# A change to a kernel

A Trainium2 kernel in raw Bass. Each change is traced through the code before it is run; then its result is given, and at the end why.

## The inputs

The reference program's inputs, by name, type and shape:

~~~text
L0_attn_a_x: float32 [16, 256, 128]
L0_attn_a_w_in: float32 [384, 128]
L0_attn_a_b_in: float32 [384]
L0_attn_a_w_out: float32 [128, 128]
L0_attn_a_b_out: float32 [128]
L0_attn_b_W_x: float32 [128, 96]
L0_attn_b_W_dt: float32 [64, 128]
L0_attn_b_b_dt: float32 [128]
L0_attn_b_A_log: float32 [128, 16]
L0_attn_b_D: float32 [128]
L0_attn_b_W_out: float32 [128, 128]
L0_attn_b_b_out: float32 [128]
L0_ffn_gate_w: float32 [128, 8]
L0_ffn_w1: float32 [8, 128, 512]
L0_ffn_w2: float32 [8, 512, 128]
~~~

## The kernel

This version passes the check below. Parts that the changes do not touch are left out, as marked.

~~~python
from contextlib import ExitStack
import concourse.bass as bass
# ... lines 3 to 9 stand in the diff
ACT = mybir.ActivationFunctionType
AX = mybir.AxisListType
LN_EPS = 1e-5
SCAN_EPS = 1e-12
class Progress:
    def __init__(self, sem, events):
        self.sem, self.events, self.told = sem, events, 0
    def at(self, event, b):
        return self.sem, b * len(self.events) + (self.events.index(event) + 1)
    def done(self, event):
        assert self.events[self.told % len(self.events)] == event, (event, self.events[self.told % len(self.events)])
        self.told += 1
        return self.sem, 1
def moe_hybrid_kernel(nc, x, wqkT, wvT, b_qk, b_v, woT, b_o, W_x, W_dt, b_dt, A_logT, D_skip, W_out, b_out2,
                      gate_w, w1, w2, out):
    NSEQ, L, D = x.shape
    T = L // P
    H = 16
    DH = D // H
    E, _, FF = w1.shape
    FC = FF // P
    R = W_dt.shape[0]
    N = A_logT.shape[0] // D
    SCALE = float(DH) ** -0.5
    assert D == P and T == 2 and FC == 4 and E == 8 and N == 16
    HALVES = 2 * E
    NSC = 3
    ROUNDS = H
    HG = 4
    LOW_COPY = (2, 1)
    CHUNKS = T * N * D // 512
# ... lines 41 to 43 left out
    with ctx:
        def sb(name, shape, dt=F32):
            return ctx.enter_context(nc.sbuf_tensor(name, shape, dt))
        def bank(name):
            return ctx.enter_context(nc.psum_tensor(name, [P, 512], F32))
        def sem(name):
            return ctx.enter_context(nc.semaphore(name))
        ident = sb("ident", [P, P])
# ... lines 52 to 57 stand in the diff
        ln_eps = sb("ln_eps", [P, 1])
        scan_eps = sb("scan_eps", [P, 1])
# ... lines 60 to 65 left out
        bo_s = sb("bo_s", [P, P])
# ... lines 67 to 69 left out
        Abc = sb("Abc", [P, N * D])
        D_s = sb("D_s", [P, P])
        wout_s = sb("wout_s", [P, P])
        bout_s = sb("bout_s", [P, P])
        gate_s = sb("gate_s", [P, E])
        w1_h = sb("w1_h", [P, E * FF], F32R)
        w1_l = sb("w1_l", [P, E * FF], F32R)
        w2_h = sb("w2_h", [P, E * FC * P], F32R)
        w2_l = sb("w2_l", [P, E * FC * P], F32R)
        xin = sb("xin", [P, T, P])
        x1 = sb("x1", [P, T, P])
        x2 = sb("x2", [P, T, P])
        x3 = sb("x3", [P, T, P])
# ... lines 83 to 89 left out
        qk = sb("qk", [P, HG, 2, L], F32R)
        v_s = sb("v_s", [P, T, P])
        nmx = sb("nmx", [P, T, H])
# ... lines 93 to 100 stand in the diff
        s_rs = sb("s_rs", [P, T])
        u_s = sb("u_s", [P, T, P])
# ... lines 103 to 119 stand in the diff
        p_rs = sb("p_rs", [P, T])
        p_xn = sb("p_xn", [P, T, P])
        p_xnT = sb("p_xnT", [P, L])
# ... lines 123 to 134 left out
        xsT_h = sb("xsT_h", [P, E, L], F32R)
        xsT_l = sb("xsT_l", [P, E, L], F32R)
# ... lines 137 to 150 stand in the diff
        rounds = range(ROUNDS)
# ... lines 152 to 168 left out
        attn_dve = Progress(sem("attn_dve"), ["st0", "stats0", "stats1", "xn0", "xn"] + in_halves("qk", "v", "max")
                            + ["rz", "attsum", "o", "x1"])
        attn_act = Progress(sem("attn_act"), ["ln", "rstd", "xnT"] + in_halves("qk", None, "exp", 1) + ["oT"])
# ... lines 172 to 183 stand in the diff
                                                           "diff", "sum", "rec", "w", "hot", "hotw", "comb"]
                                    + [f"xs{r}" for r in range(E // 2)])
            prep_act[ly] = Progress(sem(f"prep{ly}_act"), ["ln", "rstd", "xnT", "texp"] + [f"xs{r}" for r in range(E // 2)])
            prep_pe[ly] = Progress(sem(f"prep{ly}_pe"), ["xnT", "lg"] + [f"xs{r}" for r in range(E // 2)])
# ... lines 188 to 194 left out
        def has(b):
            return not isinstance(b, int) or 0 <= b < NSEQ
        def wait_latest(eng, *uses):
            for progress, event, b in uses:
                if has(b):
                    eng.wait_ge(*progress.at(event, b))
# ... lines 201 to 207 stand in the diff
                phase2(i)
# ... lines 209 to 214 left out
        last_round = [max(r for r in rounds if r % NSC == n) for n in range(NSC)]
        last_chunk = [max(k for k in chunks if k % NSC == n) for n in range(NSC)]
        def round_bank(r):
# ... lines 218 to 223 stand in the diff
        @block.sync
# ... lines 225 to 231 stand in the diff
                sp.dma_start(out_v[b], xo[:]).then_inc(s_out, 16)
            load_x(0)
            for dst, src in ((wqk_s, wqkT), (wv_s, wvT), (bqk_s, b_qk), (wo_s, woT)):
                sp.dma_start(dst[:], src).then_inc(w_attn, 16)
# ... lines 236 to 244 stand in the diff
            def phase2(i):
                if not isinstance(i, int) or i + 1 < NSEQ:
# ... lines 247 to 258 left out
        W_SCAN = 16 * 7
        @block.gpsimd
        def _(pool):
# ... lines 262 to 274 left out
            pool.affine_select(out=ident[:], in_=ident[:], compare_op=ALU.not_equal, fill=1.0, base=0,
                               pattern=[[-1, P]], channel_multiplier=1).then_inc(c_pool, 1)
            pool.affine_select(out=upto[:], in_=upto[:], compare_op=ALU.is_ge, fill=0.0, base=0,
                               pattern=[[1, P]], channel_multiplier=-1).then_inc(c_pool, 1)
            pool.affine_select(out=after[:], in_=after[:], compare_op=ALU.is_gt, fill=0.0, base=0,
# ... lines 280 to 306 stand in the diff
                    if ly == 2:
                        wait_latest(pool, (prep_pe[1], f"xs{E // 2 - 1}", b + 1), (prep_pe[2], f"xs{E // 2 - 1}", b - 1))
                    else:
                        wait_latest(pool, (prep_pe[2], f"xs{E // 2 - 1}", b - 2), (prep_pe[1], f"xs{E // 2 - 1}", b - 1))
                pool.tensor_tensor(xs[:, c], p_xn[:, c].unsqueeze(1).broadcast_to([P, E, P]),
                                   comb[:, c].unsqueeze(2).broadcast_to([P, E, P]),
                                   ALU.mult).then_inc(*prep_pool[ly].done(f"xs{c}"))
            def phase1(i):
# ... lines 315 to 347 stand in the diff
                act.wait_ge(*progress.at("ln", b))
                act.activation(rs[:], lv[:], ACT.Exp, scale=-0.5).then_inc(*progress.done("rstd"))
# ... lines 350 to 352 left out
            def attn_qk(b, g):
# ... lines 354 to 356 left out
                for n in range(2):
                    last = act.activation(qk[:, g, n, :], qk_bank(g)[:, n * L:(n + 1) * L], ACT.Identity, bias=bqk_m[:, g, n:n + 1],
                                          scale=copy_rows[:, LOW_COPY[n]:LOW_COPY[n] + 1])
                last.then_inc(*attn_act.done(f"qk{g}"))
# ... lines 361 to 367 stand in the diff
                act.wait_ge(*attn_pe.at("oT", b))
                act.activation(a_xnT[:], ma[:, 0:L], ACT.Copy).then_inc(*attn_act.done("oT"))
# ... lines 370 to 377 left out
            def scan_softplus(b):
# ... lines 379 to 381 left out
                act.activation(dneg[:], dneg[:], ACT.Ln, bias=ones[:, 0:1]).then_inc(*scan_act.done("log"))
            def scan_R(b):
                act.wait_ge(*scan_pe.at("R", b))
# ... lines 385 to 409 stand in the diff
            def prep_xnT(ly, b):
                act.wait_ge(*prep_pe[ly].at("xnT", b))
                act.activation(p_xnT[:], mp[:, 0:L], ACT.Copy).then_inc(*prep_act[ly].done("xnT"))
# ... lines 413 to 415 left out
            def prep_xsT(ly, b, r):
                act.wait_ge(*prep_pe[ly].at(f"xs{r}", b))
                wait_latest(act, *((exp_pe[l], f"h{2 * r + 1}1", n) for l, n in previous_pass(ly, b)))
                act.activation(xsT_h[:, 2 * r:2 * r + 2, :], round_bank(r)[:].rearrange("p (e t) -> p e t", e=2),
                               ACT.Copy).then_inc(*prep_act[ly].done(f"xs{r}"))
# ... lines 421 to 427 left out
            def phase1(i):
                for half in range(HALVES + 1):
# ... lines 430 to 443 left out
                    if half == 7 and has(i - 2):
                        rstd(prep_act[2], prep_dve[2], i - 2, p_mv, p_lv, p_rs)
                    if half == 8 and has(i - 2):
# ... lines 447 to 466 stand in the diff
                    if half == 3 and has(i - 1):
# ... lines 468 to 488 stand in the diff
            run(act, phase1, phase2)
        @block.vector
        def _(dve):
# ... lines 492 to 495 left out
            dve.tensor_scalar(wqk_s[:, :, 0, :], wqk_s[:, :, 0, :], SCALE, None, ALU.mult).then_inc(c_dve, 1)
            dve.tensor_scalar(bqk_s[:, :, 0], bqk_s[:, :, 0], SCALE, None, ALU.mult).then_inc(c_dve, 1)
            dve.wait_ge(c_dve, 3)
# ... lines 499 to 512 stand in the diff
                dve.wait_ge(*progress.at("st0", b))
                dve.memset(tick[:], 0.0)
                dve.bn_aggr(mv[:, 0, :], st[:, 0, :]).then_inc(*progress.done("stats0"))
# ... lines 516 to 541 left out
            def attn_out(b):
# ... lines 543 to 547 left out
                dve.tensor_tensor(v_s[:].rearrange("p c (h d) -> p (c h) d", d=DH), v_s[:].rearrange("p c (h d) -> p (c h) d", d=DH),
                                  attsum[:].rearrange("p c h -> p (c h)").unsqueeze(2).broadcast_to([P, T * H, DH]),
                                  ALU.mult).then_inc(*attn_dve.done("o"))
            def attn_add(b):
# ... lines 552 to 558 stand in the diff
                stats(scan_dve, b, x2, s_st, s_mv)
            def scan_norm(b):
# ... lines 561 to 609 stand in the diff
                dve.wait_ge(*(attn_dve.at("x1", b) if ly == 1 else scan_dve.at("x3", b)))
# ... lines 611 to 659 left out
            def prep_low(ly, b, r):
                dve.wait_ge(*prep_act[ly].at(f"xs{r}", b))
                e = slice(2 * r, 2 * r + 2)
                dve.tensor_tensor(xsT_l[:, e, :], round_bank(r)[:].rearrange("p (e t) -> p e t", e=2),
                                  xsT_h[:, e, :].bitcast(F32), ALU.subtract).then_inc(*prep_dve[ly].done(f"xs{r}"))
# ... lines 665 to 670 left out
            def phase1(i):
                for half in range(HALVES + 1):
                    if half % 2 == 1 and has(i - 1):
                        hidden(1, i - 1, half // 2, 1)
                    if half == 0 and isinstance(i, int) and i == 0:
                        attn_stats(0)
# ... lines 677 to 693 stand in the diff
                    if half == 7 and has(i - 2):
# ... lines 695 to 699 left out
                    if has(i):
                        for r in attn_rounds(half):
# ... lines 702 to 709 stand in the diff
                for half in range(HALVES + 1):
                    if half % 2 == 1 and has(i - 2):
                        hidden(2, i - 2, half // 2, 1)
                    if half == 1:
                        if has(i - 1):
                            fin_add(1, i - 1)
# ... lines 716 to 729 stand in the diff
                    if half == 7 and has(i):
# ... lines 731 to 746 stand in the diff
        @block.tensor
# ... lines 748 to 753 stand in the diff
                for c in range(T):
                    last = pe.transpose(dst[:, c * P:(c + 1) * P], src[:, c, :], ident[:])
                last.then_inc(*progress.done(event))
            def token_products(dst, srcT, w, progress, event):
                for c in range(T):
                    last = pe.matmul(dst[:, c * P:(c + 1) * P], srcT[:, c * P:(c + 1) * P], w[:], start=True, stop=True)
# ... lines 760 to 812 left out
            def scan_R(b):
                pe.wait_ge(*scan_dve.at("delta", b))
                pe.matmul(ma[:, 0:P], after[:], delta[:, 0, :], start=True, stop=False)
                pe.matmul(ma[:, 0:P], ones[:], delta[:, 1, :], start=False, stop=True)
# ... lines 817 to 834 stand in the diff
                token_products(mp, uT, wout_s, scan_pe, "out")
# ... lines 836 to 843 left out
            def prep_xsT(ly, b, r):
                if r == 0:
                    pe.wait_ge(*prep_dve[ly].at("lg", b))
                    pe.wait_ge(*prep_pool[ly].at("xs1", b))
                elif r == 1 and ly == 2:
                    wait_latest(pe, (attn_dve, "v", b + 2), (scan_act, "R", b))
                elif r == 1:
                    wait_latest(pe, (scan_act, "R", b - 1), (attn_act, "oT", b))
                else:
                    pe.wait_ge(*prep_dve[ly].at(f"xs{r - 2}", b))
                for e in range(2):
                    for c in range(T):
                        o = (e * T + c) * P
                        last = pe.transpose(round_bank(r)[:, o:o + P], xs[:, c, 2 * r + e, :], ident[:])
                last.then_inc(*prep_pe[ly].done(f"xs{r}"))
            def fin_t(ly, b):
# ... lines 860 to 865 left out
                for c in range(T):
# ... lines 867 to 872 stand in the diff
                    if e:
# ... lines 874 to 876 left out
                    for k in range(2):
                        f = slice(e * FF + (2 * w + k) * P, e * FF + (2 * w + k + 1) * P)
                        for wt, xt in ((w1_h, xsT_h), (w1_l, xsT_h), (w1_h, xsT_l)):
                            last = pe.matmul(hb[w][:, k * L:(k + 1) * L], wt[:, f], xt[:, e, :], start=(wt is w1_h and xt is xsT_h),
# ... lines 881 to 886 stand in the diff
                    for k in range(FC):
# ... lines 888 to 890 left out
                        last = pe.matmul(acc[:, 0:L], wt[:, f], ht[:, e % 2, k, :], start=(e == 0 and k == 0 and ready is exp_act and wt is w2_h),
# ... lines 892 to 894 left out
            def experts(ly, b, half):
                if half % 2 == 0:
                    expert_up(ly, b, half // 2)
# ... lines 898 to 908 stand in the diff
                        attn_xnT(i)
# ... lines 910 to 917 left out
                    if half == 8 and has(i - 2):
# ... lines 919 to 926 stand in the diff
                    if has(i - 1):
                        experts(1, i - 1, half)
                if has(i - 1):
                    expert_down(1, i - 1, E - 1)
                if has(i - 2):
                    prep_xsT(2, i - 2, E // 2 - 1)
            def phase2(i):
# ... lines 934 to 942 stand in the diff
                    if half == 4 and has(i - 1):
# ... lines 944 to 961 stand in the diff
                    prep_xsT(1, i, E // 2 - 1)
# ... lines 963 to 965 left out
def kernel(**inputs):
# ... lines 967 to 971 left out
    D = a["L0_attn_a_x"].shape[-1]
    H = 16
# ... lines 974 to 1004 left out
~~~

## The check

Each version is built for the chip and then run in the instruction-level simulator with its race detector on. The run must end, and the outputs must be finite and agree with the reference within bounds. A version can fail by a data race, a semaphore race, a deadlock, NaN or inf, wrong values, a read of memory that it has not written, or a refusal by the build. The simulator fills memory that was never written with NaN and refuses most reads of bytes that still belong to an earlier tile.

## Change 1, to the kernel above

~~~diff
--- before.py
+++ after.py
@@ -3,7 +3,6 @@
 from concourse import mybir
 P = 128
 F32 = mybir.dt.float32
-BF16 = mybir.dt.bfloat16
 F32R = mybir.dt.float32r
 U32 = mybir.dt.uint32
 ALU = mybir.AluOpType
@@ -52,6 +51,8 @@
         upto = sb("upto", [P, P])
         after = sb("after", [P, P])
         ones = sb("ones", [P, P])
+        upto_r = sb("upto_r", [P, P], F32R)
+        ones_r = sb("ones_r", [P, P], F32R)
         iota8 = sb("iota8", [P, E])
         tick = sb("tick", [P, 1])
         copy_rows = sb("copy_rows", [P, 4])
@@ -93,8 +94,6 @@
         Z = sb("Z", [P, T, H])
         rz = sb("rz", [P, T, H])
         attsum = sb("attsum", [P, T, H])
-        probs = sb("probs", [P, NSC, T, L], BF16)
-        xb1 = sb("xb1", [P, T, P])
         s_st = sb("s_st", [P, T, 6])
         s_mv = sb("s_mv", [P, T, 2])
         s_lv = sb("s_lv", [P, T])
@@ -103,17 +102,17 @@
         uT = sb("uT", [P, L])
         dlrT = sb("dlrT", [R, L])
         bc = sb("bc", [P, T, 2 * N])
-        dpre = sb("dpre", [P, T, P])
         dneg = sb("dneg", [P, T, P])
         delta = sb("delta", [P, T, P])
         du = sb("du", [P, T, P])
         Rs = sb("Rs", [P, T, P])
-        Ea = sb("Ea", [P, T, N * D])
-        rr = sb("rr", [P, T, N * D])
-        Pb = sb("Pb", [P, T, N * D])
+        SLOTS, REC_SLOTS = 4, 5
+        rings = sb("rings", [P, SLOTS + REC_SLOTS, 4 * D])
+        P_h = sb("P_h", [P, T, N * D], F32R)
+        P_l = sb("P_l", [P, T, N * D], F32R)
+        ysum = sb("ysum", [P, 4 * D])
         y_s = sb("y_s", [P, T, P])
         uD = sb("uD", [P, T, P])
-        xb2 = sb("xb2", [P, T, P])
         p_st = sb("p_st", [P, T, 6])
         p_mv = sb("p_mv", [P, T, 2])
         p_lv = sb("p_lv", [P, T])
@@ -137,14 +136,14 @@
         hid_h = sb("hid_h", [P, 2, FC, L], F32R)
         hid_l = sb("hid_l", [P, 2, FC, L], F32R)
         accT = sb("accT", [P, L])
-        w1_s = rr[:].rearrange("p c n -> p (c n)")
-        w2_s = Pb[:].rearrange("p c n -> p (c n)")
         hb = [bank("h_bank0"), bank("h_bank1")]
         acc = bank("acc_bank")
         sc = [bank(f"sc_bank{n}") for n in range(NSC)]
         ma = bank("mix_bank")
         mp = bank("prep_bank")
-        w_attn, w_scan, w_gate, w_w1, w_w2 = (sem(f"w_{n}") for n in ("attn", "scan", "gate", "w1", "w2"))
+        w_attn, w_scan, w_gate = (sem(f"w_{n}") for n in ("attn", "scan", "gate"))
+        w_loaded = [sem(f"w_loaded{e}") for e in range(E)]
+        w_high, w_low = sem("w_high"), sem("w_low")
         c_pool, c_dve, c_act = sem("const_pool"), sem("const_dve"), sem("const_act")
         s_xin = sem("xin_loaded")
         s_out = sem("out_stored")
@@ -172,12 +171,19 @@
         attn_pe = Progress(sem("attn_pe"), ["xnT"] + in_halves("qk", "v", "score") + ["oT", "out"])
         attn_pool = Progress(sem("attn_pool"), ["xb"])
         chunks = range(CHUNKS)
-        scan_dve = Progress(sem("scan_dve"), ["st0", "stats0", "stats1", "u0", "u", "dpre", "dneg", "delta", "du", "P0", "P1", "P2", "X0", "P3",
-                                              "X1", "P4", "X2", "P5", "X3", "P6", "X4", "y0", "P7", "X5", "X6", "X7", "y", "yD", "x3"])
-        scan_act = Progress(sem("scan_act"), ["ln", "rstd", "uT", "dlr", "bc", "exp", "log", "R", "E0"]
-                            + [f"{w}{k - (w != 'E')}" for k in range(1, CHUNKS) for w in "ELr"] + [f"L{CHUNKS - 1}", f"r{CHUNKS - 1}", "yT"])
+        scan_dve = Progress(sem("scan_dve"), ["st0", "stats0", "stats1", "u0", "u", "dpre", "dneg", "delta", "du", "P0", "P1", "P2",
+                                              "P3", "X0", "P4", "X1", "P5", "X2", "P6", "X3", "P7", "X4", "X5", "X6", "X7",
+                                              "x3"])
+        scan_act = Progress(sem("scan_act"), ["ln", "rstd", "uT", "dlr", "bc", "exp", "log", "R", "E0", "L0", "r0"]
+                            + [e for k in range(1, CHUNKS) for e in (f"E{k}", f"L{k}", f"h{k - 1}", f"r{k}")] + [f"h{CHUNKS - 1}", "yT"])
         scan_pe = Progress(sem("scan_pe"), ["uT", "xdbl", "dpre", "R"] + [f"S{k}" for k in chunks] + ["yT", "out"])
-        scan_pool = Progress(sem("scan_pool"), [f"arg{k}" for k in chunks] + ["uD", "xb"])
+        pool_order = ([("arg", k) for k in range(SLOTS)] + [("low", 0), ("arg", 4), ("low", 1), ("arg", 5), ("low", 2), ("arg", 6),
+                       ("low", 3), ("arg", 7), ("add", 1), ("low", 4), ("add", 2), ("low", 5), ("add", 3)],
+                      [("low", 6), ("low", 7), ("add", 5), ("add", 6), ("add", 7)])
+        tile_end = ("half", "y")
+        scan_pool = Progress(sem("scan_pool"), ["uD", "xb"] + [e for w, k in pool_order[0] + pool_order[1] for e in
+                                                               [f"{w}{k}"] + ([f"{n}{k // 4}" for n in tile_end] if w == "add" and k % 4 == 3 else [])]
+                             + ["yD"])
         prep_dve, prep_act, prep_pe, prep_pool, exp_pe, exp_act, exp_dve, fin_pe, fin_act, fin_dve = ({} for _ in range(10))
         for ly in (1, 2):
             prep_dve[ly] = Progress(sem(f"prep{ly}_dve"), ["st0", "stats0", "stats1", "xn0", "xn", "lg", "top0", "top1", "topi",
@@ -201,7 +207,7 @@
                     return
         def previous_pass(ly, b):
             return ((2, b - 2), (1, b - 1)) if ly == 1 else ((1, b + 1), (2, b - 1))
-        PREP_ROUNDS = {13: 0, 14: 1, 15: 2, 16: 3}
+        PREP_ROUNDS = {1: {10: 0, 11: 1, 12: 2, 16: 3}, 2: {13: 0, 14: 1, 15: 2, 16: 3}}
         def run(eng, phase1, phase2):
             def step(i):
                 phase1(i)
@@ -218,6 +224,10 @@
             return (mp, ma)[r % 2]
         def qk_bank(g):
             return (ma, mp)[g % 2]
+        def exp_slot(k):
+            return rings[:, k % SLOTS]
+        def rec_slot(k):
+            return rings[:, SLOTS + k % REC_SLOTS]
         def quarter(k):
             return k // 4, slice((k % 4) * 512, (k % 4 + 1) * 512), range((k % 4) * 4, (k % 4) * 4 + 4)
         block = ctx.enter_context(nc.Block())
@@ -225,7 +235,7 @@
         def _(sp):
             def load_x(b):
                 if not isinstance(b, int) or b > 0:
-                    sp.wait_ge(*attn_pool.at("xb", b - 1))
+                    sp.wait_ge(*attn_dve.at("x1", b - 1))
                 sp.dma_start(xin[:], x_v[b]).then_inc(s_xin, 16)
             def store(b):
                 sp.wait_ge(*fin_dve[2].at("x", b))
@@ -236,9 +246,12 @@
             for dst, src in ((bv_s, b_v), (bo_s, b_o)):
                 sp.dma_start(dst[:], src.partition_broadcast(P)).then_inc(w_attn, 16)
             sp.dma_start(gate_s[:], gate_w).then_inc(w_gate, 16)
-            sp.dma_start(w1_s.rearrange("p (e f) -> p e f", e=E), w1.rearrange("e d f -> d e f")).then_inc(w_w1, 16)
-            sp.dma_start(w2_s.rearrange("p (e k d) -> p e k d", e=E, k=FC),
-                         w2.rearrange("e (k f) d -> f e k d", f=P)).then_inc(w_w2, 16)
+            for e in range(E):
+                sp.dma_start(rings[:, e], w1[e]).then_inc(w_loaded[e], 16)
+            for e in range(E):
+                sp.wait_ge(w_low, e + 1)
+                sp.dma_start(rings[:, e].rearrange("p (k d) -> p k d", k=FC),
+                             w2[e].rearrange("(k f) d -> f k d", f=P)).then_inc(w_loaded[e], 16)
             def phase1(i):
                 if has(i - 3):
                     store(i - 3)
@@ -280,27 +293,62 @@
                                pattern=[[-1, P]], channel_multiplier=1).then_inc(c_pool, 1)
             pool.wait_ge(w_attn, W_ATTN)
             pool.wait_ge(w_scan, W_SCAN)
+            def split(w, e):
+                n, dst, high = ((0, w1_l, w1_h), (1, w2_l, w2_h))[w - 1]
+                pool.wait_ge(w_high, n * E + e + 1)
+                f = slice(e * FF, (e + 1) * FF)
+                pool.tensor_tensor(dst[:, f], rings[:, e], high[:, f].bitcast(F32), ALU.subtract).then_inc(w_low, 1)
             def attn_residual(b):
                 pool.wait_ge(s_xin, 16 * (b + 1))
-                wait_latest(pool, (attn_dve, "x1", b - 1))
                 pool.wait_ge(*attn_dve.at("xn", b))
-                pool.tensor_tensor(xb1[:], xin[:], bo_s[:].unsqueeze(1).broadcast_to([P, T, P]),
+                pool.tensor_tensor(xin[:], xin[:], bo_s[:].unsqueeze(1).broadcast_to([P, T, P]),
                                    ALU.add).then_inc(*attn_pool.done("xb"))
             def scan_exponents(b, k):
                 c, s, _ = quarter(k)
                 if k == 0:
                     pool.wait_ge(*scan_act.at("R", b))
-                    pool.wait_ge(c_dve, 6)
-                    wait_latest(pool, (scan_dve, "y", b - 1))
-                pool.tensor_tensor(Ea[:, c, s].rearrange("p (n d) -> p n d", d=D), Rs[:, c].unsqueeze(1).broadcast_to([P, 4, D]),
+                if k < SLOTS:
+                    wait_latest(pool, (scan_pool, f"low{k + SLOTS}", b - 1))
+                else:
+                    pool.wait_ge(*scan_pool.at(f"low{k - SLOTS}", b))
+                pool.tensor_tensor(exp_slot(k).rearrange("p (n d) -> p n d", d=D), Rs[:, c].unsqueeze(1).broadcast_to([P, 4, D]),
                                    Abc[:, s].rearrange("p (n d) -> p n d", d=D), ALU.mult).then_inc(*scan_pool.done(f"arg{k}"))
+            def scan_low(b, k):
+                c, s, _ = quarter(k)
+                pool.wait_ge(*scan_act.at(f"h{k}", b))
+                pool.tensor_tensor(P_l[:, c, s], exp_slot(k), P_h[:, c, s].bitcast(F32), ALU.subtract).then_inc(*scan_pool.done(f"low{k}"))
+            def scan_sum(b, k):
+                c = k // 4
+                pool.wait_ge(*scan_dve.at(f"X{k}", b))
+                if k % 4 == 1:
+                    if c:
+                        pool.wait_ge(*scan_pool.at("y0", b))
+                    else:
+                        wait_latest(pool, (scan_pool, "y1", b - 1))
+                    pool.tensor_tensor(ysum[:], rec_slot(k - 1), rec_slot(k), ALU.add).then_inc(*scan_pool.done(f"add{k}"))
+                    return
+                pool.wait_ge(*scan_pool.at(f"add{k - 1}", b))
+                pool.tensor_tensor(ysum[:], ysum[:], rec_slot(k), ALU.add).then_inc(*scan_pool.done(f"add{k}"))
+                if k % 4 == 3:
+                    pool.wait_ge(*scan_pool.at(f"add{k}", b))
+                    pool.tensor_tensor(ysum[:, 0:2 * D], ysum[:, 0:2 * D], ysum[:, 2 * D:4 * D],
+                                       ALU.add).then_inc(*scan_pool.done(f"half{c}"))
+                    pool.wait_ge(*scan_pool.at(f"half{c}", b))
+                    wait_latest(pool, (scan_pe, "yT", b - 1))
+                    pool.tensor_tensor(y_s[:, c], ysum[:, 0:D], ysum[:, D:2 * D], ALU.add).then_inc(*scan_pool.done(f"y{c}"))
+            def scan_order(b, part):
+                for what, k in pool_order[part]:
+                    {"arg": scan_exponents, "low": scan_low, "add": scan_sum}[what](b, k)
             def scan_rest(b):
                 pool.wait_ge(*scan_dve.at("u", b))
-                wait_latest(pool, (scan_dve, "x3", b - 1))
+                wait_latest(pool, (scan_pool, "yD", b - 1))
                 pool.tensor_tensor(uD[:], u_s[:], D_s[:].unsqueeze(1).broadcast_to([P, T, P]),
                                    ALU.mult).then_inc(*scan_pool.done("uD"))
-                pool.tensor_tensor(xb2[:], x2[:], bout_s[:].unsqueeze(1).broadcast_to([P, T, P]),
+                pool.tensor_tensor(x2[:], x2[:], bout_s[:].unsqueeze(1).broadcast_to([P, T, P]),
                                    ALU.add).then_inc(*scan_pool.done("xb"))
+            def scan_skip(b):
+                pool.wait_ge(*scan_pool.at("y1", b))
+                pool.tensor_tensor(y_s[:], y_s[:], uD[:], ALU.add).then_inc(*scan_pool.done("yD"))
             def prep_scale(ly, b, c):
                 pool.wait_ge(*prep_dve[ly].at("comb", b))
                 if c == 0:
@@ -315,33 +363,38 @@
                 if has(i):
                     attn_residual(i)
                 if has(i - 2):
+                    scan_order(i - 2, 1)
+                    scan_skip(i - 2)
                     prep_scale(2, i - 2, 0)
                     prep_scale(2, i - 2, 1)
+                if isinstance(i, int) and i == 0:
+                    for e in range(E):
+                        split(1, e)
+                    pool.wait_ge(c_act, 1)
+                    pool.tensor_scalar(Abc[:], Abc[:], -1.0, None, ALU.mult).then_inc(c_pool, 1)
+                    pool.wait_ge(c_pool, 6 + E + 4)
             def phase2(i):
                 if has(i - 1):
-                    for k in range(3):
-                        scan_exponents(i - 1, k)
+                    scan_rest(i - 1)
                 if has(i):
                     prep_scale(1, i, 0)
+                    prep_scale(1, i, 1)
+                if isinstance(i, int) and i == 0:
+                    for e in range(E):
+                        split(2, e)
                 if has(i - 1):
-                    scan_exponents(i - 1, 3)
-                if has(i):
-                    prep_scale(1, i, 1)
-                if has(i - 1):
-                    for k in range(4, CHUNKS):
-                        scan_exponents(i - 1, k)
-                    scan_rest(i - 1)
+                    scan_order(i - 1, 0)
             run(pool, phase1, phase2)
         @block.scalar
         def _(act):
             act.preload_act_table_set("natural_log_exp_and_others")
             act.wait_ge(c_pool, 6 + E + 3)
-            act.wait_ge(w_scan, W_SCAN)
-            act.activation(Abc[:], Abc[:], ACT.Exp).then_inc(c_act, 1)
-            act.wait_ge(w_w1, 16)
-            act.activation(w1_h[:], w1_s, ACT.Copy).then_inc(c_act, 1)
-            act.wait_ge(w_w2, 16)
-            act.activation(w2_h[:], w2_s, ACT.Copy).then_inc(c_act, 1)
+            act.activation(upto_r[:], upto[:], ACT.Copy)
+            act.activation(ones_r[:], ones[:], ACT.Copy)
+            def split(w, e):
+                n, dst = ((0, w1_h), (1, w2_h))[w - 1]
+                act.wait_ge(w_loaded[e], 16 * (n + 1))
+                act.activation(dst[:, e * FF:(e + 1) * FF], rings[:, e], ACT.Copy).then_inc(w_high, 1)
             def rstd(progress, dve, b, mv, lv, rs):
                 act.wait_ge(*dve.at("stats1", b))
                 act.activation(lv[:], mv[:, :, 1], ACT.Ln, bias=ln_eps[:]).then_inc(*progress.done("ln"))
@@ -361,7 +414,7 @@
             def attn_exp(b, r):
                 act.wait_ge(*attn_dve.at(f"max{r}", b))
                 for c in range(T):
-                    last = act.activation(probs[:, r % NSC, c], sc[r % NSC][:, c * L:(c + 1) * L], ACT.Exp, bias=nmx[:, c, r:r + 1],
+                    last = act.activation(sc[r % NSC][:, c * L:(c + 1) * L], sc[r % NSC][:, c * L:(c + 1) * L], ACT.Exp, bias=nmx[:, c, r:r + 1],
                                           accum_out=Z[:, c, r:r + 1])
                 last.then_inc(*attn_act.done(f"exp{r}"))
             def attn_oT(b):
@@ -385,25 +438,33 @@
                 act.activation(Rs[:], ma[:, 0:T * P].rearrange("p (c d) -> p c d", c=T),
                                ACT.Copy).then_inc(*scan_act.done("R"))
             def scan_E(b, k):
+                act.wait_ge(*scan_pool.at(f"arg{k}", b))
+                act.activation(exp_slot(k), exp_slot(k), ACT.Exp).then_inc(*scan_act.done(f"E{k}"))
+            def scan_L(b, k):
+                act.wait_ge(*scan_act.at(f"E{k}", b))
+                if k >= REC_SLOTS:
+                    last = k - REC_SLOTS
+                    act.wait_ge(*scan_pool.at(f"add{last + (last % 4 == 0)}", b))
+                elif k == 0:
+                    wait_latest(act, (scan_pool, "y1", b - 1))
+                act.activation(rec_slot(k), exp_slot(k), ACT.Ln, bias=scan_eps[:]).then_inc(*scan_act.done(f"L{k}"))
+            def scan_r(b, k):
+                act.wait_ge(*scan_act.at(f"L{k}", b))
+                act.activation(rec_slot(k), rec_slot(k), ACT.Exp, scale=-1.0).then_inc(*scan_act.done(f"r{k}"))
+            def scan_high(b, k):
                 c, s, _ = quarter(k)
-                act.wait_ge(*scan_pool.at(f"arg{k}", b))
-                act.activation(Ea[:, c, s], Ea[:, c, s], ACT.Exp).then_inc(*scan_act.done(f"E{k}"))
-            def scan_L(b, k):
-                c, s, _ = quarter(k)
-                act.wait_ge(*scan_act.at(f"E{k}", b))
+                act.wait_ge(*scan_dve.at(f"P{k}", b))
                 if k == 0:
-                    wait_latest(act, (scan_dve, f"X{CHUNKS - 1}", b - 1))
-                act.activation(rr[:, c, s], Ea[:, c, s], ACT.Ln, bias=scan_eps[:]).then_inc(*scan_act.done(f"L{k}"))
-            def scan_r(b, k):
-                c, s, _ = quarter(k)
-                act.wait_ge(*scan_act.at(f"L{k}", b))
-                act.activation(rr[:, c, s], rr[:, c, s], ACT.Exp, scale=-1.0).then_inc(*scan_act.done(f"r{k}"))
+                    wait_latest(act, (scan_pe, f"S{CHUNKS - 1}", b - 1))
+                act.activation(P_h[:, c, s], exp_slot(k), ACT.Copy).then_inc(*scan_act.done(f"h{k}"))
             def scan_exps(b, k):
                 if k < CHUNKS:
                     scan_E(b, k)
+                    scan_L(b, k)
                 if k > 0:
-                    scan_L(b, k - 1)
-                    scan_r(b, k - 1)
+                    scan_high(b, k - 1)
+                if k < CHUNKS:
+                    scan_r(b, k)
             def scan_yT(b):
                 act.wait_ge(*scan_pe.at("yT", b))
                 act.activation(uT[:], mp[:, 0:L], ACT.Copy).then_inc(*scan_act.done("yT"))
@@ -447,20 +508,28 @@
                         prep_xnT(2, i - 2)
                     if half == 10 and has(i - 2):
                         prep_texp(2, i - 2)
-                    if half in PREP_ROUNDS and has(i - 2):
-                        prep_xsT(2, i - 2, PREP_ROUNDS[half])
+                    if half in PREP_ROUNDS[2] and has(i - 2):
+                        prep_xsT(2, i - 2, PREP_ROUNDS[2][half])
                     if has(i):
                         for r in attn_rounds(half - 1):
                             attn_exp(i, r)
+                    if isinstance(i, int) and i == 0 and half < E:
+                        split(1, half)
                     if half % 2 == 0 and half < HALVES and has(i - 1):
                         hidden(1, i - 1, half // 2, 0)
             def phase2(i):
                 for half in range(HALVES + 1):
+                    if isinstance(i, int) and i == 0:
+                        if half == 0:
+                            act.wait_ge(w_scan, W_SCAN)
+                            act.activation(Abc[:], Abc[:], ACT.Exp).then_inc(c_act, 1)
+                        if half >= HALVES - E and half < HALVES:
+                            split(2, half - (HALVES - E))
                     if half % 2 == 1 and has(i - 2):
                         hidden(2, i - 2, half // 2, 1)
                     if half == 0 and has(i - 1):
                         fin_acc(1, i - 1)
-                    if half == 0 and has(i):
+                    if half == 1 and has(i):
                         attn_oT(i)
                     if half == 2 and has(i - 1):
                         rstd(scan_act, scan_dve, i - 1, s_mv, s_lv, s_rs)
@@ -468,21 +537,21 @@
                         scan_uT(i - 1)
                     if half == 4 and has(i - 1):
                         scan_xdbl(i - 1)
-                    if half == 3 and has(i):
+                    if half == 4 and has(i):
                         rstd(prep_act[1], prep_dve[1], i, p_mv, p_lv, p_rs)
-                    if half == 4 and has(i):
+                    if half == 5 and has(i):
                         prep_xnT(1, i)
                     if half == 6 and has(i - 1):
                         scan_softplus(i - 1)
-                    if half == 6 and has(i):
+                    if half == 7 and has(i):
                         prep_texp(1, i)
-                    if half == 8 and has(i - 1):
+                    if half == 9 and has(i - 1):
                         scan_R(i - 1)
-                    if half in PREP_ROUNDS and has(i):
-                        prep_xsT(1, i, PREP_ROUNDS[half])
+                    if half in PREP_ROUNDS[1] and has(i):
+                        prep_xsT(1, i, PREP_ROUNDS[1][half])
                     if 9 <= half < HALVES and has(i - 1):
                         scan_exps(i - 1, half - 9)
-                    if half == 15 and has(i + 1):
+                    if half == 8 and has(i + 1):
                         rstd(attn_act, attn_dve, i + 1, a_mv, a_lv, a_rs)
                     if half % 2 == 0 and half < HALVES and has(i - 2):
                         hidden(2, i - 2, half // 2, 0)
@@ -499,14 +568,7 @@
             for n in range(2):
                 r = LOW_COPY[n]
                 dve.tensor_scalar(bqk_m[:, :, n], bqk_s[:, :, n], copy_rows[:, r:r + 1], None, ALU.mult).then_inc(c_dve, 1)
-            dve.wait_ge(c_act, 1)
-            dve.tensor_scalar(Abc[:], Abc[:], -1.0, None, ALU.mult).then_inc(c_dve, 1)
-            dve.wait_ge(c_dve, 6)
             dve.wait_ge(w_scan, W_SCAN)
-            dve.wait_ge(c_act, 2)
-            dve.tensor_tensor(w1_l[:], w1_s, w1_h[:].bitcast(F32), ALU.subtract).then_inc(c_dve, 1)
-            dve.wait_ge(c_act, 3)
-            dve.tensor_tensor(w2_l[:], w2_s, w2_h[:].bitcast(F32), ALU.subtract).then_inc(c_dve, 1)
             def stats(progress, b, src, st, mv):
                 dve.bn_stats(st[:, 0, :], src[:, 0, :])
                 dve.bn_stats(st[:, 1, :], src[:, 1, :]).then_inc(*progress.done("st0"))
@@ -552,7 +614,7 @@
                 dve.wait_ge(*attn_pe.at("out", b))
                 wait_latest(dve, (fin_dve[1], "x", b - 1))
                 dve.wait_ge(*attn_pool.at("xb", b))
-                dve.tensor_tensor(x1[:], mp[:, 0:T * P].rearrange("p (c d) -> p c d", c=T), xb1[:],
+                dve.tensor_tensor(x1[:], mp[:, 0:T * P].rearrange("p (c d) -> p c d", c=T), xin[:],
                                   ALU.add).then_inc(*attn_dve.done("x1"))
             def scan_stats(b):
                 dve.wait_ge(*fin_dve[1].at("x", b))
@@ -561,49 +623,40 @@
                 normalise(scan_dve, scan_act, b, x2, s_mv, s_rs, u_s, ("u0", "u"))
             def scan_dpre(b):
                 dve.wait_ge(*scan_pe.at("dpre", b))
-                dve.tensor_tensor(dpre[:], ma[:, 0:T * P].rearrange("p (c d) -> p c d", c=T),
+                dve.tensor_tensor(delta[:], ma[:, 0:T * P].rearrange("p (c d) -> p c d", c=T),
                                   bdt_s[:].unsqueeze(1).broadcast_to([P, T, P]), ALU.add).then_inc(*scan_dve.done("dpre"))
                 dve.wait_ge(*scan_dve.at("dpre", b))
-                dve.scalar_tensor_tensor(out=dneg[:], in0=dpre[:], scalar=-1.0, in1=dpre[:], op0=ALU.mult,
+                dve.scalar_tensor_tensor(out=dneg[:], in0=delta[:], scalar=-1.0, in1=delta[:], op0=ALU.mult,
                                          op1=ALU.min).then_inc(*scan_dve.done("dneg"))
             def scan_delta(b):
                 dve.wait_ge(*scan_act.at("log", b))
-                dve.scalar_tensor_tensor(out=delta[:], in0=dpre[:], scalar=0.0, in1=dneg[:], op0=ALU.max,
+                dve.scalar_tensor_tensor(out=delta[:], in0=delta[:], scalar=0.0, in1=dneg[:], op0=ALU.max,
                                          op1=ALU.add).then_inc(*scan_dve.done("delta"))
                 dve.wait_ge(*scan_dve.at("delta", b))
                 dve.tensor_tensor(du[:], delta[:], u_s[:], ALU.mult).then_inc(*scan_dve.done("du"))
             def scan_inputs(b, k):
                 c, _, states = quarter(k)
-                dve.wait_ge(*scan_act.at(f"E{k}", b))
+                dve.wait_ge(*scan_act.at(f"L{k}", b))
                 if k == 0:
                     dve.wait_ge(*scan_dve.at("du", b))
                 for n in states:
-                    s = slice(n * D, (n + 1) * D)
-                    last = dve.scalar_tensor_tensor(out=Pb[:, c, s], in0=Ea[:, c, s], scalar=bc[:, c, n:n + 1],
-                                                    in1=du[:, c, :], op0=ALU.mult, op1=ALU.mult)
+                    e = exp_slot(k)[:, (n % 4) * D:(n % 4 + 1) * D]
+                    last = dve.scalar_tensor_tensor(out=e, in0=e, scalar=bc[:, c, n:n + 1], in1=du[:, c, :], op0=ALU.mult, op1=ALU.mult)
                 last.then_inc(*scan_dve.done(f"P{k}"))
             def scan_weigh(b, k):
                 c, _, states = quarter(k)
                 dve.wait_ge(*scan_pe.at(f"S{k}", b))
                 dve.wait_ge(*scan_act.at(f"r{k}", b))
                 for n in states:
-                    s = slice(n * D, (n + 1) * D)
-                    last = dve.scalar_tensor_tensor(out=Ea[:, c, s], in0=sc[k % NSC][:, (n % 4) * D:(n % 4 + 1) * D],
-                                                    scalar=bc[:, c, N + n:N + n + 1], in1=rr[:, c, s], op0=ALU.mult, op1=ALU.mult)
+                    s = slice((n % 4) * D, (n % 4 + 1) * D)
+                    last = dve.scalar_tensor_tensor(out=rec_slot(k)[:, s], in0=sc[k % NSC][:, s], scalar=bc[:, c, N + n:N + n + 1],
+                                                    in1=rec_slot(k)[:, s], op0=ALU.mult, op1=ALU.mult)
                 last.then_inc(*scan_dve.done(f"X{k}"))
-            def scan_y(b, c):
-                dve.wait_ge(*scan_dve.at(f"X{4 * c + 3}", b))
-                dve.tensor_reduce(y_s[:, c, :], Ea[:, c].rearrange("p (n d) -> p d n", n=N), AX.X,
-                                  ALU.add).then_inc(*scan_dve.done("y" if c else "y0"))
-            def scan_skip(b):
-                dve.wait_ge(*scan_pool.at("uD", b))
-                dve.wait_ge(*scan_dve.at("y", b))
-                dve.tensor_tensor(y_s[:], y_s[:], uD[:], ALU.add).then_inc(*scan_dve.done("yD"))
             def scan_add(b):
                 dve.wait_ge(*scan_pe.at("out", b))
                 wait_latest(dve, (fin_dve[2], "x", b - 1))
                 dve.wait_ge(*scan_pool.at("xb", b))
-                dve.tensor_tensor(x3[:], mp[:, 0:T * P].rearrange("p (c d) -> p c d", c=T), xb2[:],
+                dve.tensor_tensor(x3[:], mp[:, 0:T * P].rearrange("p (c d) -> p c d", c=T), x2[:],
                                   ALU.add).then_inc(*scan_dve.done("x3"))
             def prep_stats(ly, b):
                 src = x1 if ly == 1 else x3
@@ -677,17 +730,14 @@
                         attn_norm(0)
                     if half == 0 and has(i - 2):
                         scan_inputs(i - 2, 7)
-                    if half < 3 and has(i - 2):
-                        scan_weigh(i - 2, 5 + half)
+                    if half < 4 and has(i - 2):
+                        scan_weigh(i - 2, 4 + half)
                     if half == 1 and has(i - 3):
                         fin_add(2, i - 3)
                     if half in GROUP_HALVES and has(i):
                         attn_qk(i, half - 1)
                     if half == V_HALF and has(i):
                         attn_v(i)
-                    if half == 3 and has(i - 2):
-                        scan_y(i - 2, 1)
-                        scan_skip(i - 2)
                     if half == 6 and has(i - 2):
                         scan_add(i - 2)
                         prep_stats(2, i - 2)
@@ -702,8 +752,8 @@
                             attn_max(i, r)
                     if half % 2 == 0 and half < HALVES and has(i - 1):
                         hidden(1, i - 1, half // 2, 0)
-                    if half in PREP_ROUNDS and has(i - 2):
-                        prep_low(2, i - 2, PREP_ROUNDS[half])
+                    if half in PREP_ROUNDS[2] and has(i - 2):
+                        prep_low(2, i - 2, PREP_ROUNDS[2][half])
                     if half == HALVES and has(i):
                         attn_out(i)
             def phase2(i):
@@ -716,14 +766,14 @@
                             scan_stats(i - 1)
                     if half == 2 and has(i - 1):
                         scan_norm(i - 1)
-                    if half == 2 and has(i):
+                    if half == 3 and has(i):
                         attn_add(i)
                         prep_stats(1, i)
-                    if half == 3 and has(i):
+                    if half == 4 and has(i):
                         prep_norm(1, i)
                     if half == 5 and has(i - 1):
                         scan_dpre(i - 1)
-                    if half == 5 and has(i):
+                    if half == 6 and has(i):
                         prep_top(1, i)
                     if half == 7 and has(i - 1):
                         scan_delta(i - 1)
@@ -731,16 +781,14 @@
                         prep_weights(1, i)
                     if 9 <= half < HALVES and has(i - 1):
                         scan_inputs(i - 1, half - 9)
-                    if half in PREP_ROUNDS and has(i):
-                        prep_low(1, i, PREP_ROUNDS[half])
-                    if half == 14 and has(i + 1):
+                    if half in PREP_ROUNDS[1] and has(i):
+                        prep_low(1, i, PREP_ROUNDS[1][half])
+                    if half == 7 and has(i + 1):
                         attn_stats(i + 1)
-                    if half == HALVES and has(i + 1):
+                    if half == 8 and has(i + 1):
                         attn_norm(i + 1)
-                    if 11 <= half < HALVES and has(i - 1):
-                        scan_weigh(i - 1, half - 11)
-                    if half == 15 and has(i - 1):
-                        scan_y(i - 1, 0)
+                    if 12 <= half < HALVES and has(i - 1):
+                        scan_weigh(i - 1, half - 12)
                     if half % 2 == 0 and half < HALVES and has(i - 2):
                         hidden(2, i - 2, half // 2, 0)
             run(dve, phase1, phase2)
@@ -748,6 +796,7 @@
         def _(pe):
             pe.wait_ge(c_pool, 6 + E + 3)
             pe.wait_ge(w_attn, W_ATTN)
+            pe.wait_ge(c_dve, 5)
             pe.wait_ge(w_scan, W_SCAN)
             pe.wait_ge(w_gate, 16)
             def transposes(dst, src, progress, event):
@@ -817,18 +866,21 @@
                 pe.matmul(ma[:, P:2 * P], after[:], delta[:, 1, :], start=True, stop=True).then_inc(*scan_pe.done("R"))
             def scan_sums(b, k):
                 c, s, _ = quarter(k)
-                pe.wait_ge(*scan_dve.at(f"P{k}", b))
+                pe.wait_ge(*scan_pool.at(f"low{k}", b))
                 if k >= NSC:
                     pe.wait_ge(*scan_dve.at(f"X{k - NSC}", b))
                 else:
                     wait_latest(pe, (attn_act, f"exp{last_round[k]}", b + 1), (scan_dve, f"X{last_chunk[k]}", b - 1))
+                products = [(upto_r, P_h[:, c, s]), (upto_r, P_l[:, c, s])]
                 if c == 1:
-                    pe.matmul(sc[k % NSC][:], ones[:], Pb[:, 0, s], start=True, stop=False)
-                pe.matmul(sc[k % NSC][:], upto[:], Pb[:, c, s], start=(c == 0), stop=True).then_inc(*scan_pe.done(f"S{k}"))
+                    products += [(ones_r, P_h[:, 0, s]), (ones_r, P_l[:, 0, s])]
+                for n, (w, v) in enumerate(products):
+                    last = pe.matmul(sc[k % NSC][:], w[:], v, start=(n == 0), stop=(n == len(products) - 1))
+                last.then_inc(*scan_pe.done(f"S{k}"))
             def scan_yT(b):
                 wait_latest(pe, (attn_dve, f"qk{HG - 1}", b + 2), (fin_dve[2], "x", b - 1),
                             (prep_dve[1], f"xs{E // 2 - 2}", b + 1))
-                pe.wait_ge(*scan_dve.at("yD", b))
+                pe.wait_ge(*scan_pool.at("yD", b))
                 transposes(mp, y_s, scan_pe, "yT")
             def scan_proj(b):
                 pe.wait_ge(*scan_act.at("yT", b))
@@ -867,6 +919,8 @@
                     last = pe.transpose(mp[:, c * P:(c + 1) * P], accT[:, c * P:(c + 1) * P], ident[:])
                 last.then_inc(*fin_pe[ly].done("t"))
             def expert_up(ly, b, e):
+                if ly == 1 and isinstance(b, int) and b == 0:
+                    pe.wait_ge(w_low, e + 1)
                 if e % 2 == 0:
                     pe.wait_ge(*prep_dve[ly].at(f"xs{e // 2}", b))
                 for w in range(2):
@@ -881,6 +935,8 @@
                                              stop=(xt is xsT_l))
                     last.then_inc(*exp_pe[ly].done(f"h{e}{w}"))
             def expert_down(ly, b, e):
+                if ly == 1 and isinstance(b, int) and b == 0:
+                    pe.wait_ge(w_low, E + e + 1)
                 if e == 0:
                     wait_latest(pe, *((fin_act[l], "acc", n) for l, n in previous_pass(ly, b)))
                 for ready, wt, ht in ((exp_act, w2_h, hid_h), (exp_act, w2_l, hid_h), (exp_dve, w2_h, hid_l)):
@@ -898,11 +954,9 @@
                 elif half > 1:
                     expert_down(ly, b, half // 2 - 1)
             def phase1(i):
-                if isinstance(i, int) and i == 1:
-                    pe.wait_ge(c_dve, 8)
                 for half in range(HALVES):
-                    if half < 2 and has(i - 2):
-                        scan_sums(i - 2, 6 + half)
+                    if half < 3 and has(i - 2):
+                        scan_sums(i - 2, 5 + half)
                     if half == 1 and has(i - 3):
                         fin_t(2, i - 3)
                     if half == 0 and has(i):
@@ -919,8 +973,8 @@
                         prep_xnT(2, i - 2)
                     if half == 9 and has(i - 2):
                         prep_logits(2, i - 2)
-                    if half in PREP_ROUNDS and has(i - 2):
-                        prep_xsT(2, i - 2, PREP_ROUNDS[half])
+                    if half in PREP_ROUNDS[2] and has(i - 2):
+                        prep_xsT(2, i - 2, PREP_ROUNDS[2][half])
                     if has(i):
                         for r in attn_rounds(half):
                             attn_score(i, r)
@@ -934,9 +988,9 @@
                 for half in range(HALVES):
                     if half == 1 and has(i - 1):
                         fin_t(1, i - 1)
-                    if half == 0 and has(i):
+                    if half == 1 and has(i):
                         attn_oT(i)
-                    if half == 2 and has(i):
+                    if half == 3 and has(i):
                         attn_proj(i)
                     if half == 3 and has(i - 1):
                         scan_uT(i - 1)
@@ -944,18 +998,18 @@
                         scan_xdbl(i - 1)
                     if half == 5 and has(i - 1):
                         scan_dpre(i - 1)
-                    if half == 4 and has(i):
+                    if half == 5 and has(i):
                         prep_xnT(1, i)
-                    if half == 5 and has(i):
+                    if half == 6 and has(i):
                         prep_logits(1, i)
+                    if half in PREP_ROUNDS[1] and has(i):
+                        prep_xsT(1, i, PREP_ROUNDS[1][half])
+                    if half >= 11 and has(i - 1):
+                        scan_sums(i - 1, half - 11)
+                    if has(i - 2):
+                        experts(2, i - 2, half)
                     if half == 8 and has(i - 1):
                         scan_R(i - 1)
-                    if half in PREP_ROUNDS and has(i):
-                        prep_xsT(1, i, PREP_ROUNDS[half])
-                    if half >= 10 and has(i - 1):
-                        scan_sums(i - 1, half - 10)
-                    if has(i - 2):
-                        experts(2, i - 2, half)
                 if has(i - 2):
                     expert_down(2, i - 2, E - 1)
                 if has(i):
~~~

### Trace

1. Hunks in order.
   - Names and buffers: `BF16`, `probs`, `xb1`, `dpre`, `Ea`, `rr`, `Pb`, `xb2` go. `upto_r`, `ones_r`, `rings` (9 slots of 512), `P_h`, `P_l`, `ysum` come.
   - Semaphores: `w_loaded[e]`, `w_high`, `w_low` replace `w_w1`, `w_w2`; `scan_*` event lists and `pool_order` change; `PREP_ROUNDS` is split per layer.
   - SP: `load_x` waits `x1`; w1 and w2 stream through `rings[0..7]`.
   - Pool: weight low parts, in-place `xin` and `x2`, exponents in slots, `scan_low`, `scan_sum`, `scan_skip`, negation of `Abc`.
   - ACT: weight high parts, `attn_exp` in place in `sc`, `scan_L`, `scan_r`, `scan_high`, moved halves.
   - DVE: `delta` holds dpre, P and X in place, the y work goes, moved halves.
   - PE: `c_dve` 5, F32R products, `w_low` waits, moved halves.

2. Space. Removed bytes per partition: 3072 + 1024 + 1024 + 3·16384 + 1024 = 55296. Added: 1024 + 18432 + 32768 + 2048 = 54272. Usage shrinks by 1024.

3. Weight streaming. ACT `split(1,e)` waits `w_loaded[e]` 16, writes `w1_h` and increments `w_high`. Pool waits `w_high` e+1, writes `w1_l` and increments `w_low`. SP waits `w_low` e+1 before w2 lands in `rings[:, e]`, so both readers of w1 are finished. ACT then waits 32 on a semaphore whose first 16 was already consumed. Each DMA in flight has its own semaphore, as the Trainium skill's DMA page asks. For w2, pool waits 9..16. PE waits `e + 1` and `E + e + 1`; pool's wait on `w_high` carries the high parts along.

4. Startup cycle? Pool phase1(0) waits `c_act` 1, which ACT gives in phase2(0), half 0. Before that ACT needs attention 0 and the w1 and `w_scan` loads, and the DVE and PE work of attention 0 does not need pool beyond the constants and the `w_scan` loads, which pool issues ahead of this wait. `attn_residual(0)` precedes the wait and needs `xn`(0), made at DVE half 0. `prep_scale(1,0,·)` comes later on pool and its readers come later too. ACT's `split(2,·)` at halves 8..15 needs `w_low` 1..8, finished in phase1(0). No cycle. Abc: ACT Exp, `c_act`, pool multiply, then `pool.wait_ge(c_pool, 6 + E + 4)`, ahead of arg0.

5. Are `upto_r` and `ones_r` safe without an increment? ACT writes them before all its weight splits, and its queue is strict FIFO. PE first reads `upto_r` at S0, after `low0`, after ACT's `h0`, and `ones_r` at S4. Many later ACT increments stand between. `pe.wait_ge(c_dve, 5)` covers the scaled weights and `bqk_m`: after 3, two loop increments make 5.

6. Event order, which `done` asserts.
   - DVE: P0 at half 9, P1, P2, then P3 and X0 at 12, P4 X1, P5 X2, P6 X3 at 15; phase 1 gives P7 X4, X5, X6, X7. This equals the list.
   - ACT: `scan_exps(0)` gives E0, L0, r0; `scan_exps(k)` gives E, L, h(k-1), r; k=8 gives h7. Equal.
   - Pool: uD, xb, part 0 ending add3, half0, y0; part 1 low6, low7, add5, add6, add7, half1, y1; then yD. Equal.
   - The calls `scan_exps(·,7)` and `(·,8)` lie in lines left out.

7. Exponent slots. arg4 waits low0 and arg7 waits low3, both earlier in the pool order. low k waits h k, which waits P k, which waits L k, so every reader of the old slot is finished. For k<4, low(k+4) of b-1 does the same. First use: `rings[0..3]` was read by pool's own `split(2)`, whose `w_low` PE waits for in `expert_down` ahead of R(0), which arg0 waits for through ACT, and by ACT before `w_high`.

8. Reciprocal slots. L5 overwrites slot 4+0 and waits add1; L6 overwrites the slot of k=1 and waits add1 (last=1); L7 waits add2. add1 reads slots 0 and 1 together, so this is exact. L0 of the next b waits y1. ACT's first write to `rings[4]` follows arg0, after pool's last split.

9. Does L5 close a cycle? L5 ← add1 ← X1 and arg7. arg7 ← low3 ← h3, in `scan_exps(4)`. X1 ← S1 ← low1, and DVE reaches it after P4 ← L4. Nothing there needs ACT's k=5. S4 ← low4 ← h4, placed after L5 in k=5; pool puts low4 after add1. L7 ← add2 ← low4 and X2; X2 ← S2 ← low2. h6 ← P6 ← L6, with DVE first passing X2. h7 ← P7 ← L7. S3 ← X0 and low3; S7 ← X4 and low7. X7 is reached at DVE half 3, after S7 at PE half 2. The chain runs forward.

10. `P_h`, `P_l` reuse: h0 waits S7 of b-1, covering the c=0 part that S4..S7 read again. `P_l` has no such wait itself, but low k waits h k, behind h0. The products use F32R for both operands, N=512, one bank, start on the first only.

11. In-place residuals. `xin`: pool adds after `xn`, DVE reads it in `attn_add` after `xb`, and SP reloads only after `x1`. `x2`: pool adds after `u`, `scan_add` waits `xb`, and `fin_add(1,·)` for the next b is later on DVE. `u_s` is read for uD before `xb`, so the next normalise is also behind it. `uD` waits `yD` b-1.

12. `delta` as dpre: could the write meet PE's R(b-1) read? `scan_pe.at("dpre", b)` counts past R(b-1). dneg waits "dpre", and delta waits log. `y_s` waits `yT` b-1; `ysum` waits y1 or y0.

13. `attn_exp` writes `sc` fp32 over its own input. max has been waited for, and the next score must already order itself behind ACT's read. The PSUM page allows ACT 4-byte writes; nothing printed reads `probs`.

14. Moved halves, phase 2. x1 at DVE 3, then SP loads i+1, `attn_stats(i+1)` at 7, rstd at ACT 8, `attn_norm` at 8: forward. PE order: attn_proj 3, scan_uT 3, xdbl 4, dpre 5, prep_xnT 5, lg 6; ACT and DVE follow at matching halves. xs0 at 10 needs pool xs1, now ahead of `scan_order`; xs1 in `ma` waits R, made at ACT 9 after PE 8. xs2 waits DVE xs0. DVE half 12: P3 ← L3, behind ACT's xs2 copy ← PE xs2, issued before S1. Nothing loops.

15. Phase 1: X7 moved from DVE half 2 to 3, S7 from PE half 1 to 2. A max of round 1 at half 2 would be stuck if its score waits X7. `attn_rounds` and `attn_score` are left out, so this stays unproved and cannot carry the verdict. From the printed lines, `scan_weigh` stands ahead of the max calls within a half.

16. Weighing. Every printed ordering closes. The riskiest new access is ACT's reuse of a reciprocal slot at L5, closed by `act.wait_ge(*scan_pool.at(f"add{last + (last % 4 == 0)}", b))`. Remaining doubt lies in the unseen start of the attention rounds and bank waits, where a deadlock would be the likeliest failure. The forecast is a pass.

Verdict before the run: it passes the check (chance of passing: 75 in 100).

### Result

The version passed the check.

## Why change 1 passed

A near version deadlocked:

~~~text
DeadlockException: Deadlock detected!
simulate(): machine quiescent with 18 timeline(s) still parked — deadlock:
  core 0 I-1090: parked on SemWait { wait: SyncWait { sync_type: semaphore, id: 125, ant_name: Some("scan_pool"), wait_mode: sem_ge_imm, wait_value: Some(16), wait_reg: None }, receive_overhead_ns: 8 }
  core 0 I-234: parked on SemWait { wait: SyncWait { sync_type: semaphore, id: 123, ant_name: Some("scan_act"), wait_mode: sem_ge_imm, wait_value: Some(26), wait_reg: None }, receive_overhead_ns: 35 }
[cut]
~~~

From that version to this one (the hunks that bear on the fault; 4 others are left out):

~~~diff
--- before.py
+++ after.py
@@ -109,6 +107,6 @@
         du = sb("du", [P, T, P])
         Rs = sb("Rs", [P, T, P])
-        SLOTS = 4
-        rings = sb("rings", [P, 2 * SLOTS, 4 * D])
+        SLOTS, REC_SLOTS = 4, 5
+        rings = sb("rings", [P, SLOTS + REC_SLOTS, 4 * D])
         P_h = sb("P_h", [P, T, N * D], F32R)
         P_l = sb("P_l", [P, T, N * D], F32R)
@@ -181,7 +178,7 @@
                             + [e for k in range(1, CHUNKS) for e in (f"E{k}", f"L{k}", f"h{k - 1}", f"r{k}")] + [f"h{CHUNKS - 1}", "yT"])
         scan_pe = Progress(sem("scan_pe"), ["uT", "xdbl", "dpre", "R"] + [f"S{k}" for k in chunks] + ["yT", "out"])
-        pool_order = ([("arg", k) for k in range(AHEAD)] + [("arg", 3), ("low", 0), ("arg", 4), ("low", 1), ("arg", 5), ("low", 2), ("arg", 6),
-                       ("low", 3), ("arg", 7), ("low", 4), ("add", 1), ("low", 5), ("add", 2)],
-                      [("add", 3), ("low", 6), ("low", 7), ("add", 5), ("add", 6), ("add", 7)])
+        pool_order = ([("arg", k) for k in range(SLOTS)] + [("low", 0), ("arg", 4), ("low", 1), ("arg", 5), ("low", 2), ("arg", 6),
+                       ("low", 3), ("arg", 7), ("add", 1), ("low", 4), ("add", 2), ("low", 5), ("add", 3)],
+                      [("low", 6), ("low", 7), ("add", 5), ("add", 6), ("add", 7)])
         tile_end = ("half", "y")
         scan_pool = Progress(sem("scan_pool"), ["uD", "xb"] + [e for w, k in pool_order[0] + pool_order[1] for e in
@@ -231,5 +228,5 @@
             return rings[:, k % SLOTS]
         def rec_slot(k):
-            return rings[:, SLOTS + k % SLOTS]
+            return rings[:, SLOTS + k % REC_SLOTS]
         def quarter(k):
             return k // 4, slice((k % 4) * 512, (k % 4 + 1) * 512), range((k % 4) * 4, (k % 4) * 4 + 4)
@@ -446,8 +443,9 @@
             def scan_L(b, k):
                 act.wait_ge(*scan_act.at(f"E{k}", b))
-                if k >= SLOTS:
-                    act.wait_ge(*scan_pool.at(f"add{max(k - SLOTS, 1)}", b))
-                else:
-                    wait_latest(act, (scan_pool, f"add{max(k, 1) + SLOTS}", b - 1))
+                if k >= REC_SLOTS:
+                    last = k - REC_SLOTS
+                    act.wait_ge(*scan_pool.at(f"add{last + (last % 4 == 0)}", b))
+                elif k == 0:
+                    wait_latest(act, (scan_pool, "y1", b - 1))
                 act.activation(rec_slot(k), exp_slot(k), ACT.Ln, bias=scan_eps[:]).then_inc(*scan_act.done(f"L{k}"))
             def scan_r(b, k):
~~~

The place most easily broken is reuse of a reciprocal slot, because ACT waits there on Pool while Pool waits on ACT.

In the near version `rec_slot` had `SLOTS` = 4 slots, so L4 took the slot of L0 and waited `add{max(k - SLOTS, 1)}` = add1. In its event list add1 is `scan_pool` 16 and h3 is `scan_act` 26, the two values in the message. I-1090 is likely ACT's wait before L4, and I-234 likely Pool's wait in `scan_low` for low3. ACT issues h3 after L4 in `scan_exps(4)`; Pool issues add1 after low3. Each waits for something behind the other.

With `REC_SLOTS` = 5, L4 gets `rings[8]` and waits for no add, so h3 follows and low3 can run. L5 is the first reuse in a sequence and waits add1 through `act.wait_ge(*scan_pool.at(f"add{last + (last % 4 == 0)}", b))`. h4 follows L5, so add1 must precede low4, and `("arg", 7), ("add", 1), ("low", 4)` puts it there. Five slots with the old `("low", 4), ("add", 1)` would close the same cycle one chunk later (not run).

The rule comes from the code: each queue takes its waits in order.

On a chip. No chip run of this version is shown, and a pass in the simulator leaves that open.

The trace in hindsight. The forecast was right. Step 9 decided it: it follows L5 to add1, low3 and h3 "in scan_exps(4)", and notes "pool puts low4 after add1". Step 8 supplies the slot arithmetic: L5 and L6 wait add1 and L7 waits add2, which recounts correctly. Steps 13 and 15 rested on left-out lines, the ordering of the next score and `attn_rounds`; the pass settles both for this run in the simulator. Step 6 also rested on unprinted calls of `scan_exps` with 7 and 8, and the pass shows that their order fits the event list.

To carry over. When ring slots are reused between two in-order queues that wait on each other, list both issue orders around the first reuse, and check that the release awaited does not stand behind work which the waiting queue issues only afterwards.
